# A change to a kernel

A Trainium2 kernel in Tile. Each change is traced through the code before it is run; then its result is given, and at the end why.

## The reference

~~~python
import numpy as np
import jax
import jax.numpy as jnp
def _softmax(x, axis=-1):
    return jax.nn.softmax(x, axis=axis)
def _gelu(x):
    return jax.nn.gelu(x, approximate=True)
def _silu(x):
    return jax.nn.silu(x)
def _sigmoid(x):
    return jax.nn.sigmoid(x)
def _layernorm(x, axis=-1, eps=1e-05):
    m = jnp.mean(x, axis=axis, keepdims=True)
    v = jnp.var(x, axis=axis, keepdims=True)
    return (x - m) / jnp.sqrt(v + eps)
def _scatter_add(tgt, idx, src, axis=0):
    return tgt.at[idx].add(src)
def _segment_sum(src, seg, n):
    return jax.ops.segment_sum(src, seg, n)
kernel_name = 'mk_seq_postln_d1_jaxref_r8_abd0ee'
def setup_inputs(seed: int=0):
    np.random.seed(seed)
    _w = jnp.asarray
    def _L0_attn_setup():
        import jax, jax.numpy as jnp
        import numpy as np
        MAX_WAVELENGTH = 10000.0
        NEG_INF = -1000000000.0
        def apply_rope(x):
            S, D = (x.shape[1], x.shape[-1])
            inv_freq = 1.0 / MAX_WAVELENGTH ** (jnp.arange(0, D, 2, dtype=jnp.float32) / D)
            t = jnp.arange(S, dtype=jnp.float32)[:, None] * inv_freq[None, :]
            emb = jnp.concatenate([t, t], axis=-1)
            cos = jnp.cos(emb)[None, :, None, :].astype(x.dtype)
            sin = jnp.sin(emb)[None, :, None, :].astype(x.dtype)
            x1, x2 = jnp.split(x, 2, axis=-1)
            rotated = jnp.concatenate([-x2, x1], axis=-1)
            return x * cos + rotated * sin
        key = jax.random.key(seed)
        k1, k2, k3 = jax.random.split(key, 3)
        B, S, dim = (2, 256, 128)
        x = jax.random.normal(k1, (B, S, dim), dtype=jnp.float32)
        w_qkv = jax.random.normal(k2, (dim, 3 * dim), dtype=jnp.float32) * dim ** (-0.5)
        w_proj = jax.random.normal(k3, (dim, dim), dtype=jnp.float32) * dim ** (-0.5)
        b_proj = jnp.zeros((dim,), dtype=jnp.float32)
        return {'x': x, 'w_qkv': w_qkv, 'w_proj': w_proj, 'b_proj': b_proj}
    _L0_attn_in = _L0_attn_setup()
    def _L0_ffn_setup():
        import jax, jax.numpy as jnp
        import numpy as np
        N_EMBD = 128
        NUM_EXPERTS = 8
        TOP_K = 2
        D_FF = 4 * N_EMBD
        B, S = (4, 256)
        key = jax.random.key(seed)
        ks = jax.random.split(key, 7)
        scale = lambda fan_in: 1.0 / np.sqrt(fan_in)
        x = jax.random.normal(ks[0], (B, S, N_EMBD), dtype=jnp.float32)
        W_router = jax.random.normal(ks[1], (N_EMBD, NUM_EXPERTS), dtype=jnp.float32) * scale(N_EMBD)
        b_router = jnp.zeros((NUM_EXPERTS,), dtype=jnp.float32)
        W1 = jax.random.normal(ks[2], (NUM_EXPERTS, N_EMBD, D_FF), dtype=jnp.float32) * scale(N_EMBD)
        b1 = jnp.zeros((NUM_EXPERTS, D_FF), dtype=jnp.float32)
        W2 = jax.random.normal(ks[3], (NUM_EXPERTS, D_FF, N_EMBD), dtype=jnp.float32) * scale(D_FF)
        b2 = jnpp = jnp.zeros((NUM_EXPERTS, N_EMBD), dtype=jnp.float32)
        return {'x': x, 'W_router': W_router, 'b_router': b_router, 'W1': W1, 'b1': b1, 'W2': W2, 'b2': b2}
    _L0_ffn_in = _L0_ffn_setup()
    _d = {'L0_attn_x': _L0_attn_in['x'], 'L0_attn_w_qkv': _L0_attn_in['w_qkv'], 'L0_attn_w_proj': _L0_attn_in['w_proj'], 'L0_attn_b_proj': _L0_attn_in['b_proj'], 'L0_ffn_W_router': _L0_ffn_in['W_router'], 'L0_ffn_b_router': _L0_ffn_in['b_router'], 'L0_ffn_W1': _L0_ffn_in['W1'], 'L0_ffn_b1': _L0_ffn_in['b1'], 'L0_ffn_W2': _L0_ffn_in['W2'], 'L0_ffn_b2': _L0_ffn_in['b2']}
    _x0 = _d['L0_attn_x']
    _d['L0_attn_x'] = jax.random.normal(jax.random.fold_in(jax.random.key(seed), 1), (16, 256, 128), dtype=_x0.dtype)
    del _x0
    return _d
def reference(L0_attn_x, L0_attn_w_qkv, L0_attn_w_proj, L0_attn_b_proj, L0_ffn_W_router, L0_ffn_b_router, L0_ffn_W1, L0_ffn_b1, L0_ffn_W2, L0_ffn_b2):
    def _L0_attn_ref(x, w_qkv, w_proj, b_proj):
        import jax, jax.numpy as jnp
        import numpy as np
        MAX_WAVELENGTH = 10000.0
        NEG_INF = -1000000000.0
        def apply_rope(x):
            S, D = (x.shape[1], x.shape[-1])
            inv_freq = 1.0 / MAX_WAVELENGTH ** (jnp.arange(0, D, 2, dtype=jnp.float32) / D)
            t = jnp.arange(S, dtype=jnp.float32)[:, None] * inv_freq[None, :]
            emb = jnp.concatenate([t, t], axis=-1)
            cos = jnp.cos(emb)[None, :, None, :].astype(x.dtype)
            sin = jnp.sin(emb)[None, :, None, :].astype(x.dtype)
            x1, x2 = jnp.split(x, 2, axis=-1)
            rotated = jnp.concatenate([-x2, x1], axis=-1)
            return x * cos + rotated * sin
        B, S, dim = x.shape
        heads = 16
        head_dim = dim // heads
        scale = head_dim ** (-0.5)
        qkv = x @ w_qkv
        qkv = qkv.reshape(B, S, 3, heads, head_dim)
        Q, K, V = (qkv[:, :, 0], qkv[:, :, 1], qkv[:, :, 2])
        Q = apply_rope(Q)
        K = apply_rope(K)
        attn = jnp.einsum('bqhd,bkhd->bhqk', Q, K) * scale
        causal = jnp.tril(jnp.ones((S, S), dtype=bool))[None, None]
        attn = jnp.where(causal, attn, jnp.asarray(NEG_INF, attn.dtype))
        attn = jax.nn.softmax(attn, axis=-1)
        out = jnp.einsum('bhqk,bkhd->bqhd', attn, V).reshape(B, S, dim)
        return out @ w_proj + b_proj
    def _L0_ffn_ref(x, W_router, b_router, W1, b1, W2, b2):
        import jax, jax.numpy as jnp
        import numpy as np
        N_EMBD = 128
        NUM_EXPERTS = 8
        TOP_K = 2
        D_FF = 4 * N_EMBD
        B, S = (4, 256)
        Bv, Sv, D = x.shape
        flat_x = x.reshape(-1, D)
        T = flat_x.shape[0]
        logits = flat_x @ W_router + b_router
        top_vals, top_idx = jax.lax.top_k(logits, TOP_K)
        neg_inf = jnp.full_like(logits, -jnp.inf)
        sparse_logits = neg_inf.at[jnp.arange(T)[:, None], top_idx].set(top_vals)
        router_weights = jax.nn.softmax(sparse_logits, axis=-1)
        final_output = jnp.zeros_like(flat_x)
        for e in range(NUM_EXPERTS):
            expert_mask = jnp.any(top_idx == e, axis=-1)
            h = jax.nn.relu(flat_x @ W1[e] + b1[e])
            y = h @ W2[e] + b2[e]
            w = router_weights[:, e] * expert_mask.astype(x.dtype)
            final_output = final_output + y * w[:, None]
        return final_output.reshape(Bv, Sv, D)
    x = L0_attn_x
    x = _layernorm(x + _L0_attn_ref(x, L0_attn_w_qkv, L0_attn_w_proj, L0_attn_b_proj), axis=-1)
    x = _layernorm(x + _L0_ffn_ref(x, L0_ffn_W_router, L0_ffn_b_router, L0_ffn_W1, L0_ffn_b1, L0_ffn_W2, L0_ffn_b2), axis=-1)
    return x
~~~

## The kernel

This version passes the check below.

~~~python
from contextlib import ExitStack
import numpy as np
import concourse.bass as bass
import concourse.tile as tile
from concourse import mybir
from concourse.bass import ts
from concourse.masks import make_identity
from concourse._compat import with_exitstack
F32 = mybir.dt.float32
AF = mybir.ActivationFunctionType
ALU = mybir.AluOpType
AX = mybir.AxisListType
PSUM = bass.MemoryType.PSUM
P = 128
HEADS = 16
HD = 8
GROUPS = 4
EPS = 1e-5
MASKED = -1e30
@with_exitstack
def kernel_body(
    ctx: ExitStack,
    tc: tile.TileContext,
    x: bass.AP,
    w_qkv: bass.AP,
    w_proj: bass.AP,
    b_proj: bass.AP,
    w_router: bass.AP,
    b_router: bass.AP,
    w1: bass.AP,
    b1: bass.AP,
    w2: bass.AP,
    b2: bass.AP,
    rope: bass.AP,
    rows: bass.AP,
    out: bass.AP,
):
    nc = tc.nc
    B, S, D = x.shape
    E, _, FF = w1.shape
    NT = S // P
    FC = FF // P
    BB = 2
    G = BB * NT
    TB = G * P
    x_t = x.rearrange("b (t p) d -> p (b t) d", p=P)
    out_t = out.rearrange("b (t p) d -> p (b t) d", p=P)
    const = ctx.enter_context(tc.tile_pool(name="const", bufs=1))
    p2 = ctx.enter_context(tc.tile_pool(name="p2", bufs=2))
    p3 = ctx.enter_context(tc.tile_pool(name="p3", bufs=3))
    p4 = ctx.enter_context(tc.tile_pool(name="p4", bufs=4))
    ps_sc = ctx.enter_context(tc.tile_pool(name="ps_sc", bufs=2, space=PSUM))
    ps_tr = ctx.enter_context(tc.tile_pool(name="ps_tr", bufs=1, space=PSUM))
    ps_av = ctx.enter_context(tc.tile_pool(name="ps_av", bufs=1, space=PSUM))
    ps_misc = ctx.enter_context(tc.tile_pool(name="ps_misc", bufs=1, space=PSUM))
    ps_h = ctx.enter_context(tc.tile_pool(name="ps_h", bufs=2, space=PSUM))
    ps_y = ctx.enter_context(tc.tile_pool(name="ps_y", bufs=1, space=PSUM))
    xs = [const.tile([P, NT, D], F32, tag=f"x{b}", name=f"x{b}") for b in range(B)]
    wqkv_sb = const.tile([P, 3, D], F32, name="wqkv_sb")
    rope_sb = const.tile([P, 2, 2, S], F32, name="rope_sb")
    rows_sb = const.tile([P, GROUPS], F32, name="rows_sb")
    wproj_sb = const.tile([P, D], F32, name="wproj_sb")
    bproj_sb = const.tile([P, D], F32, name="bproj_sb")
    wr_sb = const.tile([P, E], F32, name="wr_sb")
    br_sb = const.tile([P, E], F32, name="br_sb")
    b1_sb = const.tile([P, E, FC], F32, name="b1_sb")
    w1_sb = const.tile([P, E, FF], F32, name="w1_sb")
    w2_sb = const.tile([P, E, FC, D], F32, name="w2_sb")
    b2_sb = const.tile([G * E, G, D], F32, name="b2_sb")
    def load_x(b):
        nc.sync.dma_start(xs[b], x_t[:, b * NT : (b + 1) * NT, :])
    load_x(0)
    nc.scalar.dma_start(wqkv_sb, w_qkv.rearrange("d (s e) -> d s e", s=3))
    nc.sync.dma_start(rope_sb, rope.rearrange("p (a c s) -> p a c s", a=2, c=2))
    nc.scalar.dma_start(rows_sb, rows)
    nc.scalar.dma_start(wproj_sb, w_proj)
    nc.scalar.dma_start(
        bproj_sb, b_proj.rearrange("(o d) -> o d", o=1).to_broadcast([P, D])
    )
    load_x(1)
    nc.sync.dma_start(wr_sb, w_router)
    nc.sync.dma_start(
        br_sb, b_router.rearrange("(o e) -> o e", o=1).to_broadcast([P, E])
    )
    with nc.allow_non_contiguous_dma(reason="a bias per partition, once"):
        nc.sync.dma_start(b1_sb, b1.rearrange("e (c p) -> p e c", p=P))
    nc.gpsimd.memset(b2_sb, 0.0)
    for g in range(G):
        nc.sync.dma_start(b2_sb[g * E : (g + 1) * E, g, :], b2)
    for e in range(E):
        nc.sync.dma_start(w1_sb[:, e, :], w1[e])
        nc.sync.dma_start(w2_sb[:, e, :, :], w2[e].rearrange("(c p) d -> p c d", p=P))
        if e + 2 < B:
            load_x(e + 2)
    for b in range(E + 2, B):
        load_x(b)
    ident = const.tile([P, P], F32, name="ident")
    make_identity(nc, ident)
    causal = const.tile([P, 4, P], F32, name="causal")
    nc.gpsimd.memset(causal, 0.0)
    nc.gpsimd.affine_select(
        out=causal,
        in_=causal,
        compare_op=ALU.is_ge,
        fill=MASKED,
        base=0,
        pattern=[[0, 4], [-1, P]],
        channel_multiplier=1,
    )
    rank = const.tile([P, G, E], F32, name="rank")
    for e in range(E):
        nc.gpsimd.memset(rank[:, :, e : e + 1], float(E - e))
    neg_half = const.tile([P, G], F32, name="neg_half")
    nc.gpsimd.memset(neg_half, -0.5)
    wsw_sb = const.tile([P, 2, D], F32, name="wsw_sb")
    for s in range(2):
        src = wqkv_sb[:, s, :].rearrange("p (h t i) -> p h t i", t=2, i=HD // 2)
        dst = wsw_sb[:, s, :].rearrange("p (h t i) -> p h t i", t=2, i=HD // 2)
        for t in range(2):
            nc.vector.tensor_copy(dst[:, :, t, :], src[:, :, 1 - t, :])
    def normalize(dst, r, n, tag):
        mv = p4.tile([P, n, 2], F32, tag=f"mv{tag}", name="mv")
        for t in range(n):
            st = p4.tile([P, 6], F32, tag=f"st{tag}", name="st")
            nc.vector.bn_stats(st, r[:, t, :])
            nc.vector.bn_aggr(mv[:, t, :], st)
        rstd = p4.tile([P, n], F32, tag=f"rstd{tag}", name="rstd")
        nc.gpsimd.tensor_scalar(rstd, mv[:, :, 1], EPS, None, ALU.add)
        nc.gpsimd.tensor_tensor(rstd, rstd, neg_half[:, :n], ALU.pow)
        for t in range(n):
            nc.vector.tensor_scalar(
                dst[:, t, :],
                r[:, t, :],
                mv[:, t, 0:1],
                rstd[:, t : t + 1],
                ALU.subtract,
                ALU.mult,
            )
    def attention(b, x1):
        xt = xs[b]
        xb = p2.tile([P, NT, D], F32, tag="xb", name="xb")
        for t in range(NT):
            nc.gpsimd.tensor_tensor(xb[:, t, :], xt[:, t, :], bproj_sb, ALU.add)
        pst = ps_misc.tile([P, S], F32, tag="misc", name="ps_xT")
        for t in range(NT):
            nc.tensor.transpose(pst[:, ts(t, P)], xt[:, t, :], ident)
        xT = p2.tile([P, S], F32, tag="xT", name="xT")
        nc.scalar.copy(xT, pst)
        yield
        turned = []
        for s in range(2):
            psq = ps_misc.tile([P, 2, S], F32, tag="misc", name="ps_qk")
            nc.tensor.matmul(
                psq[:, 0, :], wqkv_sb[:, s, :], xT, start=True, stop=True
            )
            nc.tensor.matmul(psq[:, 1, :], wsw_sb[:, s, :], xT, start=True, stop=True)
            parts = p2.tile([P, 2, S], F32, tag="parts", name="parts")
            nc.vector.tensor_tensor(parts, psq, rope_sb[:, s, :, :], ALU.mult)
            qk = p2.tile([P, S], F32, tag=f"qk{s}", name="qk")
            nc.vector.tensor_tensor(qk, parts[:, 0, :], parts[:, 1, :], ALU.add)
            turned.append(qk)
            yield
        qT, kT = turned
        kTm = p2.tile([P, 4, S], F32, tag="kTm", name="kTm")
        for j in range(4):
            nc.vector.tensor_scalar(
                kTm[:, j, :], kT, rows_sb[:, j : j + 1], None, ALU.mult
            )
        vaug = p2.tile([P, NT, HEADS, HD + 1], F32, tag="vaug", name="vaug")
        nc.gpsimd.memset(vaug[:, :, :, HD : HD + 1], 1.0)
        psv = ps_misc.tile([P, NT, D], F32, tag="misc", name="ps_v")
        for t in range(NT):
            nc.tensor.matmul(
                psv[:, t, :], xT[:, ts(t, P)], wqkv_sb[:, 2, :], start=True, stop=True
            )
        for t in range(NT):
            nc.scalar.copy(
                vaug[:, t, :, 0:HD],
                psv[:, t, :].rearrange("p (h d) -> p h d", d=HD),
            )
        yield
        units = [(0, g, range(4)) for g in range(GROUPS)]
        units += [(1, g, range(jj, jj + 2)) for jj in (0, 2) for g in range(GROUPS)]
        probs, probsT, av = {}, {}, {}
        def scores(i):
            qi, g, js = units[i]
            nk = (qi + 1) * P
            rg = slice(32 * g, 32 * g + 32)
            ps = ps_sc.tile([P, len(js), nk], F32, tag="sc", name="ps_sc")
            nc.tensor.matmul(
                ps,
                qT[rg, ts(qi, P)],
                kTm[rg, js[0] : js[0] + len(js), 0:nk],
                start=True,
                stop=True,
            )
            diag = ps[:, :, qi * P : nk]
            nc.vector.tensor_tensor(diag, diag, causal[:, : len(js), :], ALU.add)
            nmax = p4.tile([P, 4], F32, tag="nmax", name="nmax")
            nc.vector.tensor_reduce(
                nmax[:, : len(js)], ps, AX.X, ALU.max, negate=True
            )
            pr = p3.tile([P, len(js), nk], F32, tag="pr", name="pr")
            for n in range(len(js)):
                nc.scalar.activation(
                    pr[:, n, :], ps[:, n, :], AF.Exp, bias=nmax[:, n : n + 1]
                )
            probs[i] = pr
        def turn(i):
            pr = probs.pop(i).rearrange("p j k -> p (j k)")
            ps = ps_tr.tile([P, 4, P], F32, tag="tr", name="ps_tr")
            for n in range(4):
                nc.tensor.transpose(ps[:, n, :], pr[:, ts(n, P)], ident)
            pT = p3.tile([P, 4, P], F32, tag="pT", name="pT")
            if i % 3 == 2:
                nc.scalar.copy(pT, ps)
            else:
                nc.vector.tensor_copy(pT, ps)
            probsT[i] = pT
        def weigh(i):
            qi, g, js = units[i]
            pT = probsT.pop(i)
            if qi not in av:
                av[qi] = ps_av.tile([P, HEADS, 16], F32, tag="av", name="ps_av")
            for n, j in enumerate(js):
                h = 4 * g + j
                for kt in range(qi + 1):
                    nc.tensor.matmul(
                        av[qi][:, h, 0 : HD + 1],
                        pT[:, n * (qi + 1) + kt, :],
                        vaug[:, kt, h, :],
                        start=(kt == 0),
                        stop=(kt == qi),
                    )
        def finish(qi):
            rec = p2.tile([P, HEADS, 1], F32, tag="rec", name="rec")
            nc.vector.reciprocal(rec, av[qi][:, :, HD : HD + 1])
            o = p2.tile([P, HEADS, HD], F32, tag="o", name="o")
            nc.vector.tensor_tensor(
                o, av[qi][:, :, 0:HD], rec.to_broadcast([P, HEADS, HD]), ALU.mult
            )
            yield
            pso = ps_misc.tile([P, P], F32, tag="misc", name="ps_oT")
            nc.tensor.transpose(pso, o.rearrange("p h d -> p (h d)"), ident)
            oT = p2.tile([P, P], F32, tag="oT", name="oT")
            nc.scalar.copy(oT, pso)
            yield
            psp = ps_misc.tile([P, D], F32, tag="misc", name="ps_proj")
            nc.tensor.matmul(psp, oT, wproj_sb, start=True, stop=True)
            r = p2.tile([P, 1, D], F32, tag="r", name="r")
            nc.vector.tensor_tensor(r[:, 0, :], psp, xb[:, qi, :], ALU.add)
            normalize(x1[:, qi : qi + 1, :], r, 1, "a")
            yield
        last = {u[0]: i for i, u in enumerate(units)}
        ending = []
        for i in range(len(units) + 3):
            if i < len(units):
                scores(i)
            if 2 <= i < len(units) + 2:
                turn(i - 2)
            if ending and next(ending[0], True):
                ending.pop(0)
            if i >= 3:
                weigh(i - 3)
                qi = units[i - 3][0]
                if last[qi] == i - 3:
                    ending.append(finish(qi))
                    next(ending[-1])
            yield
        for f in ending:
            for _ in f:
                yield
    def experts(blk, x1):
        psx = ps_misc.tile([P, TB], F32, tag="misc", name="ps_x1T")
        for g in range(G):
            nc.tensor.transpose(psx[:, ts(g, P)], x1[:, g, :], ident)
        x1T = p2.tile([P, TB], F32, tag="x1T", name="x1T")
        nc.scalar.copy(x1T, psx)
        yield
        psl = ps_misc.tile([P, G, E], F32, tag="misc", name="ps_lg")
        for g in range(G):
            nc.tensor.matmul(
                psl[:, g, :], x1T[:, ts(g, P)], wr_sb, start=True, stop=True
            )
        def small(name, last=E):
            return p2.tile([P, G, last], F32, tag=name, name=name)
        def wide(t):
            return t.to_broadcast([P, G, E])
        V = nc.vector
        lg = small("lg")
        for g in range(G):
            V.tensor_tensor(lg[:, g, :], psl[:, g, :], br_sb, ALU.add)
        def first_max(v, tag):
            m, key, k = small(f"m{tag}", 1), small(f"key{tag}"), small(f"k{tag}", 1)
            hot = small(f"hot{tag}")
            V.tensor_reduce(m, v, AX.X, ALU.max)
            V.tensor_tensor(key, v, wide(m), ALU.is_equal)
            V.tensor_tensor(key, key, rank, ALU.mult)
            V.tensor_reduce(k, key, AX.X, ALU.max)
            V.tensor_tensor(hot, key, wide(k), ALU.is_equal)
            return m, hot
        m1, hot1 = first_max(lg, "1")
        rest = small("rest")
        V.scalar_tensor_tensor(rest, hot1, -3e38, lg, ALU.mult, ALU.add)
        _, hot2 = first_max(rest, "2")
        V.tensor_tensor(hot1, hot1, hot2, ALU.add)
        ex = small("ex")
        V.tensor_tensor(ex, lg, wide(m1), ALU.subtract)
        nc.scalar.activation(ex, ex, AF.Exp)
        V.tensor_tensor(ex, ex, hot1, ALU.mult)
        total = small("total", 1)
        V.tensor_reduce(total, ex, AX.X, ALU.add)
        V.reciprocal(total, total)
        wt = small("wt")
        V.tensor_tensor(wt, ex, wide(total), ALU.mult)
        yield
        acc = p2.tile([P, G, D], F32, tag="acc", name="acc")
        psy = None
        def output_biases():
            psw = ps_misc.tile([G * E, P], F32, tag="misc", name="ps_wT")
            nc.tensor.matmul(
                psw, wt.rearrange("p g e -> p (g e)"), ident, start=True, stop=True
            )
            wT = p2.tile([G * E, P], F32, tag="wT", name="wT")
            nc.scalar.copy(wT, psw)
            yield
            psb = ps_misc.tile([P, G, D], F32, tag="misc", name="ps_b2")
            nc.tensor.matmul(psb, wT, b2_sb, start=True, stop=True)
            V.tensor_tensor(acc, psb, x1, ALU.add)
            yield
        biases = output_biases()
        hidden = {}
        for e in range(E + 1):
            if e < E:
                hT = p2.tile([P, FC, TB], F32, tag="hT", name="hT")
                hidden[e] = hT
            if e > 0:
                psy = ps_y.tile([P, G, D], F32, tag="y", name="ps_y")
            for c in range(max(FC, G)):
                if e < E and c < FC:
                    psh = ps_h.tile([P, TB], F32, tag="h", name="ps_h")
                    nc.tensor.matmul(
                        psh, w1_sb[:, e, ts(c, P)], x1T, start=True, stop=True
                    )
                    nc.scalar.activation(
                        hidden[e][:, c, :], psh, AF.Relu, bias=b1_sb[:, e, c : c + 1]
                    )
                if e == 0 and c > 0:
                    next(biases, None)
                if e > 0 and c < G:
                    for f in range(FC):
                        nc.tensor.matmul(
                            psy[:, c, :],
                            hidden[e - 1][:, f, ts(c, P)],
                            w2_sb[:, e - 1, f, :],
                            start=(f == 0),
                            stop=(f == FC - 1),
                        )
                yield
            if e > 0:
                for g in range(G):
                    V.scalar_tensor_tensor(
                        acc[:, g, :],
                        psy[:, g, :],
                        wt[:, g, e - 1 : e],
                        acc[:, g, :],
                        ALU.mult,
                        ALU.add,
                    )
        y = p2.tile([P, G, D], F32, tag="yout", name="yout")
        normalize(y, acc, G, "f")
        nc.sync.dma_start(out_t[:, blk * G : (blk + 1) * G, :], y)
        yield
    ATT_STEPS, FFN_STEPS = 44, 39
    before = None
    for blk in range(B // BB + 1):
        x1 = None
        attn = iter(())
        if blk < B // BB:
            x1 = p2.tile([P, G, D], F32, tag="x1", name="x1")
            def both(blk=blk, x1=x1):
                for n in range(BB):
                    yield from attention(blk * BB + n, x1[:, n * NT : (n + 1) * NT, :])
            attn = both()
        ffn = experts(blk - 1, before) if before is not None else iter(())
        owed = 0
        for _ in attn:
            owed += FFN_STEPS
            while owed >= ATT_STEPS:
                owed -= ATT_STEPS
                next(ffn, None)
        for _ in ffn:
            pass
        before = x1
_INS = [
    "L0_attn_x",
    "L0_attn_w_qkv",
    "L0_attn_w_proj",
    "L0_attn_b_proj",
    "L0_ffn_W_router",
    "L0_ffn_b_router",
    "L0_ffn_W1",
    "L0_ffn_b1",
    "L0_ffn_W2",
    "L0_ffn_b2",
]
_OUTS = [((16, 256, 128), "float32")]
def _rope(S):
    inv = (1.0 / np.float32(10000.0) ** (np.arange(0, HD, 2, dtype=np.float32) / HD)).astype(np.float32)
    t = np.arange(S, dtype=np.float32)[None, :] * np.concatenate([inv, inv])[:, None]
    sign = np.where(np.arange(HD) < HD // 2, -1.0, 1.0)[:, None]
    cos, sin = np.cos(t.astype(np.float64)), sign * np.sin(t.astype(np.float64))
    scale = HD**-0.5
    one = np.concatenate([cos * scale, sin * scale, cos, sin], axis=1)
    return np.tile(one, (HEADS, 1)).astype(np.float32)
def _rows():
    return (np.arange(P)[:, None] % 32 // HD == np.arange(4)[None, :]).astype(np.float32)
def kernel(**inputs):
    import concourse.bacc as _bacc
    from concourse.bass_utils import run_bass_kernel_spmd as _run
    nc = _bacc.Bacc("TRN2", target_bir_lowering=False, num_devices=1)
    given = {name: np.ascontiguousarray(inputs[name]) for name in _INS}
    given["rope"] = _rope(given["L0_attn_x"].shape[1])
    given["rows"] = _rows()
    arrays, args = {}, []
    for name, a in given.items():
        arrays[f"in_{name}_dram"] = a
        args.append(
            nc.dram_tensor(
                f"in_{name}_dram", a.shape, mybir.dt.from_np(a.dtype), kind="ExternalInput"
            ).ap()
        )
    for i, (shape, dtype) in enumerate(_OUTS):
        dt = mybir.dt.from_np(np.dtype(dtype))
        args.append(nc.dram_tensor(f"out_{i}_dram", shape, dt, kind="ExternalOutput").ap())
    with tile.TileContext(nc) as tc:
        kernel_body(tc, *args)
    r = _run(nc, [arrays], core_ids=[0])
    got = tuple(r.results[0][f"out_{i}_dram"] for i in range(len(_OUTS)))
    return got[0]
~~~

## The check

Each version is built for the chip and then run in the instruction-level simulator with its race detector on. The run must end, and the outputs must be finite and agree with the reference within bounds. A version can fail by a data race, a semaphore race, a deadlock, NaN or inf, wrong values, a read of memory that it has not written, or a refusal by the build. The simulator fills memory that was never written with NaN and refuses most reads of bytes that still belong to an earlier tile. Tile gives a tile its slot at its first write; tiles of one tag take their slots in the order in which the code first writes them, while other ready work may be reordered; a deadlock over slots is found when the kernel is built.

## Change 1, to the kernel above

~~~diff
--- before.py
+++ after.py
@@ -7,10 +7,13 @@
 from concourse.masks import make_identity
 from concourse._compat import with_exitstack
 F32 = mybir.dt.float32
+I32 = mybir.dt.int32
 AF = mybir.ActivationFunctionType
 ALU = mybir.AluOpType
 AX = mybir.AxisListType
 PSUM = bass.MemoryType.PSUM
+DRAM = bass.MemoryType.DRAM
+SP = mybir.EngineType.SP
 P = 128
 HEADS = 16
 HD = 8
@@ -36,25 +39,25 @@
     out: bass.AP,
 ):
     nc = tc.nc
+    V = nc.vector
     B, S, D = x.shape
     E, _, FF = w1.shape
     NT = S // P
     FC = FF // P
-    BB = 2
-    G = BB * NT
-    TB = G * P
+    ROUTED = [8, 8]
+    TG = max(ROUTED) * NT
     x_t = x.rearrange("b (t p) d -> p (b t) d", p=P)
     out_t = out.rearrange("b (t p) d -> p (b t) d", p=P)
     const = ctx.enter_context(tc.tile_pool(name="const", bufs=1))
     p2 = ctx.enter_context(tc.tile_pool(name="p2", bufs=2))
     p3 = ctx.enter_context(tc.tile_pool(name="p3", bufs=3))
     p4 = ctx.enter_context(tc.tile_pool(name="p4", bufs=4))
+    dram = ctx.enter_context(tc.tile_pool(name="dram", bufs=1, space=DRAM))
     ps_sc = ctx.enter_context(tc.tile_pool(name="ps_sc", bufs=2, space=PSUM))
     ps_tr = ctx.enter_context(tc.tile_pool(name="ps_tr", bufs=1, space=PSUM))
     ps_av = ctx.enter_context(tc.tile_pool(name="ps_av", bufs=1, space=PSUM))
     ps_misc = ctx.enter_context(tc.tile_pool(name="ps_misc", bufs=1, space=PSUM))
-    ps_h = ctx.enter_context(tc.tile_pool(name="ps_h", bufs=2, space=PSUM))
-    ps_y = ctx.enter_context(tc.tile_pool(name="ps_y", bufs=1, space=PSUM))
+    ps_f = ctx.enter_context(tc.tile_pool(name="ps_f", bufs=3, space=PSUM))
     xs = [const.tile([P, NT, D], F32, tag=f"x{b}", name=f"x{b}") for b in range(B)]
     wqkv_sb = const.tile([P, 3, D], F32, name="wqkv_sb")
     rope_sb = const.tile([P, 2, 2, S], F32, name="rope_sb")
@@ -64,9 +67,11 @@
     wr_sb = const.tile([P, E], F32, name="wr_sb")
     br_sb = const.tile([P, E], F32, name="br_sb")
     b1_sb = const.tile([P, E, FC], F32, name="b1_sb")
-    w1_sb = const.tile([P, E, FF], F32, name="w1_sb")
-    w2_sb = const.tile([P, E, FC, D], F32, name="w2_sb")
-    b2_sb = const.tile([G * E, G, D], F32, name="b2_sb")
+    b2_sb = const.tile([1, E, D], F32, name="b2_sb")
+    x1_sb = const.tile([P, B * NT, D], F32, name="x1_sb")
+    lg_sb = const.tile([P, B * NT, E], F32, name="lg_sb")
+    O2, OB, ON, WROW = FF, FF + FC * D, FF + FC * D + D, FF + FC * D + D + FC
+    pack = dram.tile([E, P, WROW], F32, name="pack")
     def load_x(b):
         nc.sync.dma_start(xs[b], x_t[:, b * NT : (b + 1) * NT, :])
     load_x(0)
@@ -84,18 +89,43 @@
     )
     with nc.allow_non_contiguous_dma(reason="a bias per partition, once"):
         nc.sync.dma_start(b1_sb, b1.rearrange("e (c p) -> p e c", p=P))
-    nc.gpsimd.memset(b2_sb, 0.0)
-    for g in range(G):
-        nc.sync.dma_start(b2_sb[g * E : (g + 1) * E, g, :], b2)
+    nc.sync.dma_start(b2_sb, b2.rearrange("(o e) d -> o e d", o=1))
+    for b in range(2, B):
+        load_x(b)
     for e in range(E):
-        nc.sync.dma_start(w1_sb[:, e, :], w1[e])
-        nc.sync.dma_start(w2_sb[:, e, :, :], w2[e].rearrange("(c p) d -> p c d", p=P))
-        if e + 2 < B:
-            load_x(e + 2)
-    for b in range(E + 2, B):
-        load_x(b)
+        nc.sync.dma_start(pack[e, :, 0:O2], w1[e])
+        nc.sync.dma_start(
+            pack[e, :, O2:OB].rearrange("p (c d) -> p c d", c=FC),
+            w2[e].rearrange("(c p) d -> p c d", p=P),
+        )
     ident = const.tile([P, P], F32, name="ident")
     make_identity(nc, ident)
+    ones = const.tile([P, P], F32, name="ones")
+    nc.gpsimd.memset(ones, 1.0)
+    before = const.tile([P, P], F32, name="before")
+    nc.gpsimd.affine_select(
+        out=before,
+        in_=ones,
+        compare_op=ALU.is_gt,
+        fill=0.0,
+        base=0,
+        pattern=[[1, P]],
+        channel_multiplier=-1,
+    )
+    rank = const.tile([P, TG, E], F32, name="rank")
+    for e in range(E):
+        nc.gpsimd.memset(rank[:, :, e : e + 1], float(E - e))
+    NB_MAX = TG * 2 + E - 1
+    first = const.tile([1, NB_MAX, E], F32, name="first")
+    nc.gpsimd.iota(
+        first,
+        pattern=[[P, NB_MAX], [0, E]],
+        base=0,
+        channel_multiplier=0,
+        allow_small_or_imprecise_dtypes=True,
+    )
+    neg_half = const.tile([P, NT], F32, name="neg_half")
+    nc.gpsimd.memset(neg_half, -0.5)
     causal = const.tile([P, 4, P], F32, name="causal")
     nc.gpsimd.memset(causal, 0.0)
     nc.gpsimd.affine_select(
@@ -107,28 +137,42 @@
         pattern=[[0, 4], [-1, P]],
         channel_multiplier=1,
     )
-    rank = const.tile([P, G, E], F32, name="rank")
-    for e in range(E):
-        nc.gpsimd.memset(rank[:, :, e : e + 1], float(E - e))
-    neg_half = const.tile([P, G], F32, name="neg_half")
-    nc.gpsimd.memset(neg_half, -0.5)
     wsw_sb = const.tile([P, 2, D], F32, name="wsw_sb")
     for s in range(2):
         src = wqkv_sb[:, s, :].rearrange("p (h t i) -> p h t i", t=2, i=HD // 2)
         dst = wsw_sb[:, s, :].rearrange("p (h t i) -> p h t i", t=2, i=HD // 2)
         for t in range(2):
             nc.vector.tensor_copy(dst[:, :, t, :], src[:, :, 1 - t, :])
+    nb1 = const.tile([P, E, FC], F32, name="nb1")
+    nc.gpsimd.tensor_scalar(nb1, b1_sb, -1.0, None, ALU.mult)
+    nc.scalar.dma_start(pack[:, :, ON:WROW].rearrange("e p c -> p e c"), nb1)
+    def output_bias(e):
+        w2_sb = p2.tile([P, FC, D], F32, tag="w2", name="w2_sb")
+        nc.scalar.dma_start(w2_sb, w2[e].rearrange("(c p) d -> p c d", p=P))
+        ps = ps_f.tile([P, D], F32, tag="f", name="ps_b2")
+        for c in range(FC):
+            nc.tensor.matmul(
+                ps,
+                b1_sb[:, e, c : c + 1].to_broadcast([P, P]),
+                w2_sb[:, c, :],
+                start=(c == 0),
+                stop=False,
+            )
+        nc.tensor.matmul(ps, ones[0:1, :], b2_sb[0:1, e, :], start=False, stop=True)
+        bias = p2.tile([P, D], F32, tag="b2all", name="b2all")
+        nc.scalar.copy(bias, ps)
+        nc.scalar.dma_start(pack[e, :, OB:ON], bias)
     def normalize(dst, r, n, tag):
         mv = p4.tile([P, n, 2], F32, tag=f"mv{tag}", name="mv")
         for t in range(n):
             st = p4.tile([P, 6], F32, tag=f"st{tag}", name="st")
-            nc.vector.bn_stats(st, r[:, t, :])
-            nc.vector.bn_aggr(mv[:, t, :], st)
+            V.bn_stats(st, r[:, t, :])
+            V.bn_aggr(mv[:, t, :], st)
         rstd = p4.tile([P, n], F32, tag=f"rstd{tag}", name="rstd")
         nc.gpsimd.tensor_scalar(rstd, mv[:, :, 1], EPS, None, ALU.add)
         nc.gpsimd.tensor_tensor(rstd, rstd, neg_half[:, :n], ALU.pow)
         for t in range(n):
-            nc.vector.tensor_scalar(
+            V.tensor_scalar(
                 dst[:, t, :],
                 r[:, t, :],
                 mv[:, t, 0:1],
@@ -270,128 +314,242 @@
         for f in ending:
             for _ in f:
                 yield
-    def experts(blk, x1):
-        psx = ps_misc.tile([P, TB], F32, tag="misc", name="ps_x1T")
-        for g in range(G):
-            nc.tensor.transpose(psx[:, ts(g, P)], x1[:, g, :], ident)
-        x1T = p2.tile([P, TB], F32, tag="x1T", name="x1T")
+    def logits(b):
+        t0 = b * NT
+        psx = ps_misc.tile([P, S], F32, tag="misc", name="ps_x1T")
+        for t in range(NT):
+            nc.tensor.transpose(psx[:, ts(t, P)], x1_sb[:, t0 + t, :], ident)
+        x1T = p2.tile([P, S], F32, tag="x1T", name="x1T")
         nc.scalar.copy(x1T, psx)
         yield
-        psl = ps_misc.tile([P, G, E], F32, tag="misc", name="ps_lg")
-        for g in range(G):
+        psl = ps_misc.tile([P, NT, E], F32, tag="misc", name="ps_lg")
+        for t in range(NT):
             nc.tensor.matmul(
-                psl[:, g, :], x1T[:, ts(g, P)], wr_sb, start=True, stop=True
-            )
+                psl[:, t, :], x1T[:, ts(t, P)], wr_sb, start=True, stop=True
+            )
+        for t in range(NT):
+            V.tensor_tensor(lg_sb[:, t0 + t, :], psl[:, t, :], br_sb, ALU.add)
+        yield
+    class Routed:
+        def __init__(self, r, b0, n):
+            self.t0, self.T = b0 * NT, n * NT
+            self.NB = 2 * self.T + E - 1
+            self.name = f"g{r}"
+            self.rows = dram.tile([self.NB * P, D], F32, tag=f"rows{r}", name="rows")
+            self.back = dram.tile([self.NB * P, D], F32, tag=f"back{r}", name="back")
+            self.wt = const.tile([P, 2, self.T], F32, tag=f"wt{r}", name="wt")
+            self.dest = const.tile([P, 2, self.T], I32, tag=f"dest{r}", name="dest")
+            self.expert = const.tile([1, self.NB], I32, tag=f"expert{r}", name="expert")
+    def route(g):
+        T, t0 = g.T, g.t0
+        lg = lg_sb[:, t0 : t0 + T, :]
         def small(name, last=E):
-            return p2.tile([P, G, last], F32, tag=name, name=name)
+            return p2.tile([P, T, last], F32, tag=name, name=name)
         def wide(t):
-            return t.to_broadcast([P, G, E])
-        V = nc.vector
-        lg = small("lg")
-        for g in range(G):
-            V.tensor_tensor(lg[:, g, :], psl[:, g, :], br_sb, ALU.add)
+            return t.to_broadcast([P, T, E])
         def first_max(v, tag):
             m, key, k = small(f"m{tag}", 1), small(f"key{tag}"), small(f"k{tag}", 1)
             hot = small(f"hot{tag}")
             V.tensor_reduce(m, v, AX.X, ALU.max)
             V.tensor_tensor(key, v, wide(m), ALU.is_equal)
-            V.tensor_tensor(key, key, rank, ALU.mult)
+            V.tensor_tensor(key, key, rank[:, :T, :], ALU.mult)
             V.tensor_reduce(k, key, AX.X, ALU.max)
             V.tensor_tensor(hot, key, wide(k), ALU.is_equal)
             return m, hot
         m1, hot1 = first_max(lg, "1")
         rest = small("rest")
         V.scalar_tensor_tensor(rest, hot1, -3e38, lg, ALU.mult, ALU.add)
-        _, hot2 = first_max(rest, "2")
-        V.tensor_tensor(hot1, hot1, hot2, ALU.add)
-        ex = small("ex")
-        V.tensor_tensor(ex, lg, wide(m1), ALU.subtract)
-        nc.scalar.activation(ex, ex, AF.Exp)
-        V.tensor_tensor(ex, ex, hot1, ALU.mult)
-        total = small("total", 1)
-        V.tensor_reduce(total, ex, AX.X, ALU.add)
-        V.reciprocal(total, total)
-        wt = small("wt")
-        V.tensor_tensor(wt, ex, wide(total), ALU.mult)
-        yield
-        acc = p2.tile([P, G, D], F32, tag="acc", name="acc")
-        psy = None
-        def output_biases():
-            psw = ps_misc.tile([G * E, P], F32, tag="misc", name="ps_wT")
+        m2, hot2 = first_max(rest, "2")
+        hot = small("hot")
+        V.tensor_tensor(hot, hot1, hot2, ALU.add)
+        psc = ps_misc.tile([P, 2, T, E], F32, tag="misc", name="ps_count")
+        nc.tensor.matmul(psc[:, 0], before, hot, start=True, stop=True)
+        nc.tensor.matmul(psc[:, 1], ones, hot, start=True, stop=True)
+        runs = p2.tile([P, E, T + 1], F32, tag="runs", name="runs")
+        V.tensor_copy(runs[:, :, 0:T], psc[:, 1].rearrange("p t e -> p e t"))
+        total = p2.tile([P, E, 1], F32, tag="total", name="total")
+        V.tensor_reduce(total, runs[:, :, 0:T], AX.X, ALU.add)
+        fill = p2.tile([P, E, 1], I32, tag="fill", name="fill")
+        V.tensor_scalar(fill, total, -1.0, None, ALU.mult)
+        V.tensor_scalar(fill, fill, P - 1, None, ALU.bitwise_and)
+        V.tensor_copy(runs[:, :, T : T + 1], fill)
+        ends = p2.tile([P, E, T + 1], F32, tag="ends", name="ends")
+        flat = runs.rearrange("p e t -> p (e t)")
+        V.tensor_tensor_scan(
+            ends.rearrange("p e t -> p (e t)"),
+            ones[:, 0:1].to_broadcast([P, E * (T + 1)]),
+            flat,
+            0.0,
+            ALU.mult,
+            ALU.add,
+        )
+        less = p2.tile([1, g.NB, E], F32, tag="less", name="less")
+        V.tensor_tensor(
+            less,
+            first[:, : g.NB, :],
+            ends[0:1, :, T : T + 1].rearrange("p e o -> p o e").to_broadcast([1, g.NB, E]),
+            ALU.is_ge,
+        )
+        which = p2.tile([1, g.NB, 1], F32, tag="which", name="which")
+        V.tensor_reduce(which, less, AX.X, ALU.add)
+        V.tensor_scalar(
+            g.expert.rearrange("p (n o) -> p n o", o=1), which, float(E - 1), None, ALU.min
+        )
+        V.tensor_tensor(ends, ends, runs, ALU.subtract)
+        place = small("place")
+        V.tensor_tensor(
+            place, psc[:, 0], ends[:, :, 0:T].rearrange("p e t -> p t e"), ALU.add
+        )
+        for k, h in enumerate((hot1, hot2)):
+            V.tensor_tensor(h, h, place, ALU.mult)
+            with nc.allow_low_precision(reason="whole numbers"):
+                V.tensor_reduce(
+                    g.dest[:, k, :].rearrange("p (t o) -> p t o", o=1), h, AX.X, ALU.add
+                )
+        yield
+        d = small("d", 1)
+        V.tensor_tensor(d, m2, m1, ALU.subtract)
+        nc.scalar.activation(d, d, AF.Exp)
+        s = small("s", 1)
+        V.tensor_scalar(s, d, 1.0, None, ALU.add)
+        w0 = g.wt[:, 0, :].rearrange("p (t o) -> p t o", o=1)
+        V.reciprocal(w0, s)
+        V.tensor_tensor(g.wt[:, 1, :].rearrange("p (t o) -> p t o", o=1), d, w0, ALU.mult)
+        yield
+        for t in range(T):
+            for k in range(2):
+                put = nc.gpsimd.indirect_dma_start(
+                    out=g.rows[:, :],
+                    out_offset=bass.IndirectOffsetOnAxis(
+                        ap=g.dest[:, k, t : t + 1], axis=0
+                    ),
+                    in_=x1_sb[:, t0 + t, :],
+                    in_offset=None,
+                    bounds_check=g.NB * P - 1,
+                    oob_is_err=False,
+                )
+                tc.declare_no_dep(put.ins, group=f"put{g.name}", reason="rows of their own")
+                tc.add_to_no_dep_group(f"put{g.name}", put.ins)
+            yield
+    def block(g, j):
+        e = nc.values_load(
+            g.expert[0:1, j : j + 1],
+            engines=[SP],
+            min_val=0,
+            max_val=E - 1,
+            skip_runtime_bounds_check_because="it is a sum of E comparisons, at most E - 1",
+        )
+        w = p3.tile([P, WROW], F32, tag="w", name="w")
+        nc.sync.dma_start(w, pack[bass.ds(e, 1), :, :].rearrange("o p f -> (o p) f"))
+        rows_in = p3.tile([P, D], F32, tag="rows_in", name="rows_in")
+        nc.sync.dma_start(rows_in, g.rows[ts(j, P), :])
+        yield
+        pst = ps_f.tile([P, P], F32, tag="f", name="ps_rT")
+        nc.tensor.transpose(pst, rows_in, ident)
+        rT = p3.tile([P, P], F32, tag="rT", name="rT")
+        nc.scalar.copy(rT, pst)
+        yield
+        psh = ps_f.tile([P, FC, P], F32, tag="f", name="ps_h")
+        for c in range(FC):
+            nc.tensor.matmul(psh[:, c, :], w[:, ts(c, P)], rT, start=True, stop=True)
+            if c % 2:
+                yield
+        hT = p3.tile([P, FC, P], F32, tag="hT", name="hT")
+        V.tensor_tensor(
+            hT,
+            psh,
+            w[:, ON:WROW].rearrange("p (c o) -> p c o", o=1).to_broadcast([P, FC, P]),
+            ALU.max,
+        )
+        yield
+        psy = ps_f.tile([P, D], F32, tag="f", name="ps_y")
+        for c in range(FC):
             nc.tensor.matmul(
-                psw, wt.rearrange("p g e -> p (g e)"), ident, start=True, stop=True
-            )
-            wT = p2.tile([G * E, P], F32, tag="wT", name="wT")
-            nc.scalar.copy(wT, psw)
-            yield
-            psb = ps_misc.tile([P, G, D], F32, tag="misc", name="ps_b2")
-            nc.tensor.matmul(psb, wT, b2_sb, start=True, stop=True)
-            V.tensor_tensor(acc, psb, x1, ALU.add)
-            yield
-        biases = output_biases()
-        hidden = {}
-        for e in range(E + 1):
-            if e < E:
-                hT = p2.tile([P, FC, TB], F32, tag="hT", name="hT")
-                hidden[e] = hT
-            if e > 0:
-                psy = ps_y.tile([P, G, D], F32, tag="y", name="ps_y")
-            for c in range(max(FC, G)):
-                if e < E and c < FC:
-                    psh = ps_h.tile([P, TB], F32, tag="h", name="ps_h")
-                    nc.tensor.matmul(
-                        psh, w1_sb[:, e, ts(c, P)], x1T, start=True, stop=True
+                psy,
+                hT[:, c, :],
+                w[:, O2 + c * D : O2 + (c + 1) * D],
+                start=(c == 0),
+                stop=(c == FC - 1),
+            )
+            if c % 2:
+                yield
+        y = p3.tile([P, D], F32, tag="y", name="y")
+        V.tensor_tensor(y, psy, w[:, OB:ON], ALU.add)
+        nc.scalar.dma_start(g.back[ts(j, P), :], y)
+        yield
+    def combine(g):
+        for b in range(g.T // NT):
+            acc = p3.tile([P, NT, D], F32, tag="acc", name="acc")
+            for n in range(NT):
+                t = b * NT + n
+                for k in range(2):
+                    yk = p4.tile([P, D], F32, tag=f"yk{k}", name="yk")
+                    nc.gpsimd.indirect_dma_start(
+                        out=yk,
+                        out_offset=None,
+                        in_=g.back[:, :],
+                        in_offset=bass.IndirectOffsetOnAxis(
+                            ap=g.dest[:, k, t : t + 1], axis=0
+                        ),
+                        bounds_check=g.NB * P - 1,
+                        oob_is_err=False,
                     )
-                    nc.scalar.activation(
-                        hidden[e][:, c, :], psh, AF.Relu, bias=b1_sb[:, e, c : c + 1]
-                    )
-                if e == 0 and c > 0:
-                    next(biases, None)
-                if e > 0 and c < G:
-                    for f in range(FC):
-                        nc.tensor.matmul(
-                            psy[:, c, :],
-                            hidden[e - 1][:, f, ts(c, P)],
-                            w2_sb[:, e - 1, f, :],
-                            start=(f == 0),
-                            stop=(f == FC - 1),
-                        )
-                yield
-            if e > 0:
-                for g in range(G):
                     V.scalar_tensor_tensor(
-                        acc[:, g, :],
-                        psy[:, g, :],
-                        wt[:, g, e - 1 : e],
-                        acc[:, g, :],
+                        acc[:, n, :],
+                        yk,
+                        g.wt[:, k, t : t + 1],
+                        acc[:, n, :] if k else x1_sb[:, g.t0 + t, :],
                         ALU.mult,
                         ALU.add,
                     )
-        y = p2.tile([P, G, D], F32, tag="yout", name="yout")
-        normalize(y, acc, G, "f")
-        nc.sync.dma_start(out_t[:, blk * G : (blk + 1) * G, :], y)
-        yield
-    ATT_STEPS, FFN_STEPS = 44, 39
-    before = None
-    for blk in range(B // BB + 1):
-        x1 = None
-        attn = iter(())
-        if blk < B // BB:
-            x1 = p2.tile([P, G, D], F32, tag="x1", name="x1")
-            def both(blk=blk, x1=x1):
-                for n in range(BB):
-                    yield from attention(blk * BB + n, x1[:, n * NT : (n + 1) * NT, :])
-            attn = both()
-        ffn = experts(blk - 1, before) if before is not None else iter(())
+                yield
+            y = p3.tile([P, NT, D], F32, tag="yout", name="yout")
+            normalize(y, acc, NT, "f")
+            t = g.t0 + b * NT
+            nc.scalar.dma_start(out_t[:, t : t + NT, :], y)
+            yield
+    def chain(*parts):
+        for p in parts:
+            yield from p
+    def interleave(a, a_steps, b, b_steps):
         owed = 0
-        for _ in attn:
-            owed += FFN_STEPS
-            while owed >= ATT_STEPS:
-                owed -= ATT_STEPS
-                next(ffn, None)
-        for _ in ffn:
+        for _ in a:
+            owed += b_steps
+            while owed >= a_steps:
+                owed -= a_steps
+                next(b, None)
+        return b
+    ATT_STEPS = 24
+    FFN_STEPS = 9
+    groups, b0 = [], 0
+    for r, n in enumerate(ROUTED):
+        groups.append(Routed(r, b0, n))
+        b0 += n
+    biases = (output_bias(e) for e in range(E))
+    pending = iter(())
+    for g in groups:
+        n, first_b = g.T // NT, g.t0 // NT
+        attn = chain(
+            *(chain(attention(b, x1_sb[:, b * NT : (b + 1) * NT, :]), logits(b)) for b in range(first_b, first_b + n))
+        )
+        if g.t0 == 0:
+            for i, _ in enumerate(attn):
+                if i % (2 * ATT_STEPS // E * 2) == 0:
+                    next(biases, None)
+            for _ in biases:
+                pass
+        else:
+            p = groups[0]
+            left = interleave(attn, n * ATT_STEPS, pending, (p.NB - 6) * FFN_STEPS)
+            pending = left
+        for _ in route(g):
+            next(pending, None)
+            next(pending, None)
+        for _ in pending:
             pass
-        before = x1
+        pending = chain(*(block(g, j) for j in range(g.NB)), combine(g))
+    for _ in pending:
+        pass
 _INS = [
     "L0_attn_x",
     "L0_attn_w_qkv",
~~~

### Trace

1. Hunks in order.
- Names: I32, DRAM, SP; `V` is hoisted. `ROUTED = [8, 8]`, `NT` = 2, so `TG` = 16.
- Pools: adds `dram`; `ps_h` (2) and `ps_y` (1) become `ps_f` (3).
- Constants: `w1_sb` and `w2_sb` leave SBUF for DRAM `pack` [8,128,1156]; `x1_sb`, `lg_sb`, `ones`, `before`, `first` are new; `b2_sb`, `rank`, `neg_half` are reshaped.
- Loads: all of x, then weights into `pack`; `nb1` = -b1 goes into its last columns.
- `output_bias(e)`: tags `w2`, `b2all`, PSUM `f`.
- `logits(b)`: tags `misc`, `x1T`, writes `lg_sb`.
- `Routed`: DRAM `rows` and `back` [NB*128,128], SBUF `wt`, `dest`, `expert`.
- `route`, `block`, `combine`: sort, scatter, expert blocks, gather.
- Driver: attention interleaved with the previous group's blocks.

2. PSUM: `ps_sc` 2 + `ps_tr` 1 + `ps_av` 1 + `ps_misc` 1 + `ps_f` 3 = 8 banks, all of them. `psc` is 2·16·8·4 = 1024 B; `psh` is 4·128·4 = 2048 B, exactly one bank. SBUF const is near 50 KiB and `w` takes 3·4624 B; far from the limit.

3. Is `pack` fully written before a block reads a row of 1156? Columns 0:512 come from w1, 512:1024 from w2, 1024:1152 from `output_bias`, 1152:1156 from `nb1`. The biases are drained with `for _ in biases: pass` before any block is traced. Complete for all eight experts.

4. Bias algebra. relu(h+b1) = max(h,-b1)+b1. `hT` = max(psh, nb1), and the row bias is b1·W2 + b2. In `output_bias` four matmuls with K=128 open with `start=(c == 0)`, then a K=1 matmul of `ones[0:1, :]` and b2 closes the group. `psy + w[:, OB:ON]` gives the reference y.

5. `psh` takes four `start=True` matmuls in one bank. Each group is a single matmul on its own 128 columns. A start clears bits and not data, as the Trainium skill's PSUM page states, so finished columns survive.

6. Ranking. `before[p,j]` keeps 1 where j - p > 0; matmul row j counts partitions p < j. `ones` yields tile totals on every partition. `fill` = (-total) & 127: total 500 gives 12, making 512. The scan gives inclusive ends over (e, t) with the fill at t = T; subtracting `runs` gives exclusive starts. `place` adds start and count. A token's two experts differ, so the destinations are unique, as a scatter requires.

7. Is NB enough? Sum of ceil(n_e/128) with sum n_e = 16·128·2 = 4096 is at most 32 + 7 = 39 = `NB`. No dest is larger than 4991 = `g.NB * P - 1`. Expert of block j is the number of ends ≤ 128j, clamped to 7: j = 0 gives the first nonempty expert, and a trailing j gives 8, clamped to 7. In bounds.

8. Orders. Scatters to `g.rows` are exempt only within group `put…`; their rows are disjoint. Block loads read `g.rows` outside that group, so Tile keeps their dependency on the puts. Gathers read `g.back[:, :]`, depending on every store. The internals of the no-dependency calls are not printed.

9. Slots. One block runs at a time in `chain`; its `f` tiles are taken in the order rT, h, y, each consumed by the following evacuation. `misc` tiles in `logits` and `route` are each consumed with no yield while held. No cyclic wait appears. The generator arguments are unpacked immediately, so `g` and `b` bind correctly.

10. Operands. No GpSimd operand is in PSUM (`nb1`, `first` and `before` are in SBUF). `less` broadcasts a middle dimension of one partition. The tensor_tensor with `psh` has one PSUM input. The int32 reduce is under `allow_low_precision`. These hold.

11. Who writes each byte of `g.rows` that `nc.sync.dma_start(rows_in, g.rows[ts(j, P), :])` reads? The only writers are the indirect puts: 16 tiles · 2 · 128 = 4096 rows. The blocks j = 0..38 read 39·128 = 4992 rows. So 896 rows, in both groups, have no writer at all. No memset or zero DMA fills `rows`.

12. Could the gaps be unread? They are the `fill` slots at the end of each expert's segment, plus whole trailing blocks. With n_e = 500, rows 500..511 of that segment are gaps, and its fourth block reads them with 116 valid rows. The loop is static over `range(g.NB)`, so all of them are read whatever the data.

13. What follows from the read? If the load is let through, `rows_in` has NaN on the padding partitions. `nc.tensor.transpose(pst, rows_in, ident)` contracts over those partitions; if evaluated arithmetically as in.T @ identity, NaN·0 reaches valid tokens too. If the transpose only moves data, NaN stays in padding columns through the w1 matmul, and `combine` never gathers the `g.back` rows of the padding. Final outputs might then be clean, but the unwritten read has already happened and NaN is on the way.

14. `back`: all 39 blocks store 128 rows, so the gathers find written rows. The combine uses weights 1/(1+d) and d/(1+d) with d = exp(m2-m1), matching a two-way softmax, and adds x1 at k = 0. Correct.

15. Weighing: routing arithmetic, capacity, PSUM and dependencies close. The surviving fault is certain on every schedule: 896 scratch rows per group are loaded without a writer, first met at the earliest block that has padding. NaN downstream would be its consequence if the load is let through. The forecast is a failure by a read of never-written memory; the remaining doubt is how the simulator treats DRAM scratch.

Verdict before the run: it reads memory that it has not written, or goes out of bounds (chance of passing: 30 in 100).

### Result

The version produced NaN or inf.

~~~text
NonfiniteError: rows_188 has 8320 nan elements, 50.78125%
~~~

## Trying a fix

Step 11 found it, and step 12 why the gaps are read: the message's `rows_188` is a tile named "rows". 8320 elements at 50.78125% make 16384, one 128 by 128 block, with 65 rows unwritten. A repair must write every row before the puts.

~~~diff
--- before.py
+++ after.py
@@ -103,4 +103,6 @@
     ones = const.tile([P, P], F32, name="ones")
     nc.gpsimd.memset(ones, 1.0)
+    zeros = const.tile([P, D], F32, name="zeros")
+    nc.gpsimd.memset(zeros, 0.0)
     before = const.tile([P, P], F32, name="before")
     nc.gpsimd.affine_select(
@@ -337,4 +339,6 @@
             self.name = f"g{r}"
             self.rows = dram.tile([self.NB * P, D], F32, tag=f"rows{r}", name="rows")
+            for j in range(self.NB):
+                nc.sync.dma_start(self.rows[ts(j, P), :], zeros)
             self.back = dram.tile([self.NB * P, D], F32, tag=f"back{r}", name="back")
             self.wt = const.tile([P, 2, self.T], F32, tag=f"wt{r}", name="wt")
~~~

The 39 stores per group cover all 4992 rows, so padding rows hold zeros and every block stays finite. `zeros` adds 512 bytes per partition. The new risk is order: the stores lie outside the `put` group, so the puts should wait for them, but the internals of `declare_no_dep` are not printed. A fault beyond the first block load may also have been hidden, though the trace closes the later arithmetic. Chance of passing: 77 in 100.

The patched version passed the check.

The run confirms that every row of `g.rows` now has a writer and that no later fault shows; the patched version was not run on a chip. The patch cures the fault and gives up no part of the change, but each group's puts come after 39 more stores. "must write every row before the puts" is too strong: only the 896 rows without a put in each group lacked a writer, each needing one before its load. A store that also covers rows with a put, as here, does have to come before that put.

## Why change 1 failed

The rule comes from the check: memory that was never written holds NaN, so a load needs a writer for every byte that it takes, whether or not the result is used later. Before the change there was no DRAM scratch and no padding: each expert worked on all columns of `x1T`, which `nc.scalar.copy(x1T, psx)` had written whole.

On a chip the padding would hold leftover bytes. `combine` gathers only `g.dest` rows, and the later matmuls keep tokens apart. Only the transpose against `ident` could mix them, if it multiplies a leftover NaN or inf by zero. Whether it does is not settled here, so harm is unclear (not run).

The trace in hindsight. The forecast was right about the cause: step 11 decided it by listing the writers of `g.rows`, and step 12 showed that the static loop reads the gaps whatever the data. The verdict's other branch, an access out of bounds, did not occur. The run reported the read as NaN in the data rather than as a refused read. The result settles step 15's doubt about DRAM scratch: it is checked, and its unwritten bytes count as NaN. Step 13's question about the transpose stays open. Step 8 left the internals of the no-dependency calls unseen; the verdict does not rest on them, and the patched version passed with those calls unchanged.

To carry over. When a change replaces dense work by a scatter into blocks padded to a fixed size, count the rows the scatter writes against the rows the block loop loads, and find a writer for each padding row before its first load.
